# A change to a kernel

A Trainium2 kernel in raw Bass. Each change is traced through the code before it is run; then its result is given, and at the end why.

## The inputs

From the reference program:

~~~python
kernel_name = 'mk_gnn_preln_d1_gnn_r8_016087'
_drawn_inputs = setup_inputs
def setup_inputs(seed: int=0):
    np.random.seed(seed)
    _w = jnp.asarray
    def _rec_inputs():
        import jax
        import jax.numpy as jnp
        _gk = jax.random.key(seed)
        x = -0.000202 + 1 * jax.random.normal(jax.random.fold_in(_gk, 1), (6250, 128), jnp.float32)
        src = jax.random.randint(jax.random.fold_in(_gk, 2), (100000,), 0, 6250, jnp.int32)
        dst = jax.random.randint(jax.random.fold_in(_gk, 3), (100000,), 0, 6250, jnp.int32)
        _o = jnp.argsort(dst, stable=True)
        src = src[_o]
        dst = dst[_o]
        return (x, src, dst)
    x, src, dst = _rec_inputs()
    def _L0_gnn_setup():
        import jax, jax.numpy as jnp
        import numpy as np
        N_NODES = 6250
        N_EDGES = 75000
        D_IN = 128
        D_OUT = 128
        key = jax.random.key(seed)
        k1, k2, k3, k4 = jax.random.split(key, 4)
        x = jax.random.normal(k1, (N_NODES, D_IN), dtype=jnp.float32)
        edge_index = jax.random.randint(k2, (2, N_EDGES), 0, N_NODES, dtype=jnp.int64)
        W1 = jax.random.normal(k3, (2 * D_IN, D_OUT), dtype=jnp.float32) * (1.0 / np.sqrt(2 * D_IN))
        b1 = jnp.zeros((D_OUT,), dtype=jnp.float32)
        W2 = jax.random.normal(k4, (D_OUT, D_OUT), dtype=jnp.float32) * (1.0 / np.sqrt(D_OUT))
        b2 = jnp.zeros((D_OUT,), dtype=jnp.float32)
        return {'x': x, 'edge_index': edge_index, 'W1': W1, 'b1': b1, 'W2': W2, 'b2': b2}
    _L0_gnn_all = _L0_gnn_setup()
    _L0_gnn_in = {k: v for k, v in _L0_gnn_all.items() if k in ('W1', 'b1', 'W2', 'b2')}
    del _L0_gnn_all
    return {'x': x, 'src': src, 'dst': dst, 'L0_gnn_W1': _L0_gnn_in['W1'], 'L0_gnn_b1': _L0_gnn_in['b1'], 'L0_gnn_W2': _L0_gnn_in['W2'], 'L0_gnn_b2': _L0_gnn_in['b2']}
def setup_inputs(seed=0):
    import zlib
    import numpy as np
    out = dict(_drawn_inputs(seed))
    spreads = {'L0_gnn_b1': (0.0, 0.1), 'L0_gnn_b2': (0.0, 0.1)}
    factors = {}
    for name, (base, spread) in spreads.items():
        noise = np.random.default_rng([zlib.crc32(name.encode()), seed]).standard_normal(out[name].shape)
        drawn = base * np.exp(spread * noise) if base else spread * noise
        out[name] = jnp.asarray(drawn.astype(out[name].dtype))
    for name, factor in factors.items():
        out[name] = (out[name] * factor).astype(out[name].dtype)
    return out
~~~

## The kernel

This version passes the check below. Parts that the changes do not touch are left out, as marked.

~~~python
from contextlib import ExitStack
import concourse.bass as bass
from concourse import mybir
def gnn_kernel(nc, x, src, dst, w1, b1, w2, b2, out):
    f32, bf16, i32 = mybir.dt.float32, mybir.dt.bfloat16, mybir.dt.int32
    ALU, ACT, AX = mybir.AluOpType, mybir.ActivationFunctionType, mybir.AxisListType
    N, F = x.shape
    E = src.shape[0]
    P = 128
    GE = 512
    GT = GE // P
    NG = -(-E // GE)
    NJ = -(-E // P)
    FRONT = (NG * GT - NJ) * P
    FIRST_T = FRONT // P
    GR = 2
    RE = GR * GE
    R = -(-(E + FRONT) // RE)
    MT = RE // P
    E_TAIL = E + FRONT - (R - 1) * RE
    WN = 42
    KW = 3 * WN
    NP = 125
    NT = N // NP
    BT = 4
    NB = -(-NT // BT)
    NA = 112
    assert NP * NT == N and NG == R * GR and 0 < FRONT < GE and RE - GE < E_TAIL < RE and 96 < R <= P
    X_CUTS = [0, 1, 3, 6, 10, NB]
    NO_NODE = N
    WIDE_OFF = 1024.0
    NO_SCATTER = 20000.0
    PENALTY = -3.0e38
    EPS = 1e-5
    RING = 20
    AHEAD = 8
    QS = 3
    PS = 3
    RS = 4
    NRAW = 9
    NSTEP = NB + NRAW
    assert NRAW <= RING
    q_table = nc.dram_tensor("q_table", (N, F), f32, kind="Internal").ap()
    p_planes = nc.dram_tensor("p_planes", (N, 3, F), bf16, kind="Internal").ap()
    rows_dram = nc.dram_tensor("rows_dram", (R, GR * 2 * GE), bf16, kind="Internal").ap()
    p_table = nc.dram_tensor("p_table", (N + P, F), f32, kind="Internal").ap()
    p_index = nc.dram_tensor("p_index", (R, RE), i32, kind="Internal").ap()
    s_index = nc.dram_tensor("s_index", (R, RE), i32, kind="Internal").ap()
    wide_out = nc.dram_tensor("wide_out", (N, F), f32, kind="Internal").ap()
    ctx = ExitStack()
    with ctx:
        def sb(name, shape, dt):
            return ctx.enter_context(nc.sbuf_tensor(name, shape, dt))
        def sem(name):
            return ctx.enter_context(nc.semaphore(name))
        ident = sb("ident", [P, P], f32)
# ... lines 57 to 63 left out
        eps_col = sb("eps_col", [P, 1], f32)
        w1_sb = sb("w1_sb", [P, 2, F], f32)
        w1_diff = sb("w1_diff", [P, F], f32)
        w2_sb = sb("w2_sb", [P, F], f32)
        b1_col = sb("b1_col", [P, 1], f32)
        b2_rows = sb("b2_rows", [P, F], f32)
        x_sb = sb("x_sb", [NP, NT, F], f32)
        stats = sb("stats", [P, 2, BT, 6], f32)
        mean_var = sb("mean_var", [P, 2, BT, 2], f32)
        std = sb("std", [P, 2, BT], f32)
        rstd = sb("rstd", [P, 2, BT], f32)
        shift = sb("shift", [P, 2, BT], f32)
        hT_sb = sb("hT_sb", [P, NT, NP], f32)
# ... lines 77 to 79 left out
        src_row = sb("src_row", [R, RE], i32)
        src_row_f = sb("src_row_f", [R, RE], f32)
        dst_x = sb("dst_x", [R, RE + 2], i32)
        base_f = sb("base_f", [R, GR], f32)
        end_f = sb("end_f", [R, GR], f32)
        wide = sb("wide", [R, GR], f32)
        near_end = sb("near_end", [R, 1], i32)
        near_end_f = sb("near_end_f", [R, 1], f32)
        reaches = sb("reaches", [R, GR], f32)
        base_w = sb("base_w", [R, GR], f32)
        change = sb("change", [R, RE + 1], f32)
        rowpack = sb("rowpack", [R, GR, 2, GE], bf16)
        rel_last = sb("rel_last", [R, RE], f32)
        base_row = sb("base_row", [1, NG], i32)
        base_c = sb("base_c", [1, NG], i32)
        end_row = sb("end_row", [1, NG], i32)
        wide_row = sb("wide_row", [1, NG + 1], f32)
        any_wide_i = sb("any_wide_i", [1, 1], i32)
        idx_all = sb("idx_all", [P, R, MT], i32)
        rel_last_col = sb("rel_last_col", [P, R, MT], f32)
        G = sb("G", [P, RING, GT, F], f32)
        p_win = sb("p_win", [KW, AHEAD, F], bf16)
        rowbuf = sb("rowbuf", [P, AHEAD, 2, GE], bf16)
        x_win = sb("x_win", [WN, AHEAD, F], f32)
        onehot = sb("onehot", [KW, 2, GE], bf16)
        H = sb("H", [P, 2, GE], f32)
        S = sb("S", [P, 2, GE], f32)
        h_sb = S[:, :, :].rearrange("p k (t f) -> p k t f", f=F)
        L = sb("L", [P, 2, GT, WN], f32)
        ST = sb("ST", [P, 2, GT, F + 1], f32)
        t_win = sb("t_win", [WN, 2, F], f32)
        res = sb("res", [WN, RS, F], f32)
# ... lines 112 to 114 left out
        bank = [ctx.enter_context(nc.psum_tensor(f"bank{i}", [P, GE], f32)) for i in range(8)]
        hT_ps, q_ps, p_ps, col_ps = bank[0:2], bank[2:4], bank[4:6], bank[6:8]
        A_ps, M_ps, ST_ps, sel_ps = bank[0:2], bank[2], bank[3], bank[6:8]
        iota_free_ps = bank[4][:, 0:WN]
        S_ = {n: sem(n) for n in """
            dve_init pool_init ident_ready weights_in wdiff_ready src_in dst_in edges_memset base_in bias_in
            x_in0 x_in1 x_in2 x_in3 x_in4 x_copied
            sqrt_warm stats_done mv_done sqrt_done rstd_done shift_done h_dve h_act transp_done hT_done q_done q_evac raw_evac
            p_done p_hi p_sub p_mid p_lo
            src_f_dve src_f_act src_T idx_ready base_c_ready dve_row change_ready rows_ready rel_last_ready wide_ready
            rel_T rel_col_ready rows_stored anyw_ready dve_small
            px_done gi_done h_done m_done scan_done onehot_done tr_done st_evac L_done sel_done fin_done res_done
            out_stored released
            slow_v slow_store slow_idx slow_gather slow_scatter slow_zero slow_table slow_rows slow_raw raw_ready
            """.split()}
        gathered = [sem(f"gathered{c}") for c in range(RING)]
        win_in = [sem(f"win_in{c}") for c in range(AHEAD)]
        row_in = [sem(f"row_in{c}") for c in range(AHEAD)]
        xw_in = [sem(f"xw_in{c}") for c in range(AHEAD)]
        q_stored = [sem(f"q_stored{c}") for c in range(QS)]
        p_stored = [sem(f"p_stored{c}") for c in range(PS)]
        raw_in = [sem(f"raw_in{g}") for g in range(NRAW)]
        def wait(eng, name, value):
            if value > 0:
                eng.wait_ge(S_[name] if isinstance(name, str) else name, value)
        def tiles_of(b):
            return min(BT, NT - b * BT)
        def tiles_in(g):
            return range(FIRST_T if g == 0 else 0, GT)
        def tiles_gathered(g, slots=1):
            return sum(len(tiles_in(k)) for k in range(g % slots, g + 1, slots) if k >= NRAW)
        def uses(slots, c, n):
            return (n - c + slots - 1) // slots
        def q_table_stored(eng):
            for c in range(QS):
                eng.wait_ge(q_stored[c], 32 * uses(QS, c, NB))
        def p_planes_stored(eng):
            for c in range(PS):
                eng.wait_ge(p_stored[c], 32 * uses(PS, c, NB))
        def tiles_at(s):
            return range(tiles_of(s)) if s < NB else tiles_in(s - NB)
        def rows_at(s):
            return NP if s < NB else P
        def source(s, t):
            return x_sb[:, s * BT + t, :] if s < NB else G[:, s - NB, t, :]
        def dve_tiles(s):
            return [t for t in tiles_at(s) if t % 2 == 0]
        def act_tiles(s):
            return [t for t in tiles_at(s) if t % 2 == 1]
        block = ctx.enter_context(nc.Block())
        @block.sync
        def _(sp):
            x_nodes = x.rearrange("(p t) f -> p t f", t=NT)
            def load_x(k):
                t0, t1 = X_CUTS[k] * BT, min(X_CUTS[k + 1] * BT, NT)
                sp.dma_start(x_sb[0:NA, t0:t1, :], x_nodes[0:NA, t0:t1, :]).then_inc(S_[f"x_in{k}"], 16)
                sp.dma_start(x_sb[NA:NP, t0:t1, :], x_nodes[NA:NP, t0:t1, :]).then_inc(S_[f"x_in{k}"], 16)
            sp.wait_ge(S_["edges_memset"], 2)
            sp.dma_start(src_row[1:R - 1, :], src[RE - FRONT:E - E_TAIL].rearrange("(r e) -> r e", e=RE)).then_inc(S_["src_in"], 16)
            sp.dma_start(src_row[0:1, FRONT:RE], src[0:RE - FRONT].rearrange("(r e) -> r e", r=1)).then_inc(S_["src_in"], 16)
            sp.dma_start(src_row[R - 1:R, 0:E_TAIL], src[E - E_TAIL:E].rearrange("(r e) -> r e", r=1)).then_inc(S_["src_in"], 16)
            for k in range(5):
                load_x(k)
            q_nodes = q_table.rearrange("(p t) f -> p t f", t=NT)
            for b in range(NB):
                n, c = tiles_of(b), b % QS
                sp.wait_ge(S_["q_evac"], b + 1)
                rows = q_rows[:, c, 0:n * F].rearrange("p (t f) -> p t f", f=F)
                sp.dma_start(q_nodes[0:NA, b * BT:b * BT + n, :], rows[0:NA]).then_inc(q_stored[c], 16)
                sp.dma_start(q_nodes[NA:NP, b * BT:b * BT + n, :], rows[NA:NP]).then_inc(q_stored[c], 16)
            def load_row(g):
                c = g % AHEAD
                wait(sp, "scan_done", g - AHEAD + 1)
                wait(sp, "onehot_done", g - AHEAD + 1)
                sp.dma_start(rowbuf[:, c, :, :].rearrange("p a e -> p (a e)"),
                             bass.AP(rows_dram.tensor, g * 2 * GE, [[0, P], [1, 2 * GE]])).then_inc(row_in[c], 16)
            sp.wait_ge(S_["rows_ready"], 2)
            sp.dma_start(rows_dram[:, :], rowpack[:, :, :, :].rearrange("r u a e -> r (u a e)")).then_inc(S_["rows_stored"], 16)
            plane_nodes = p_planes.rearrange("(p t) a f -> p (t a f)", t=NT)
            for b in range(NB):
                n, c = tiles_of(b), b % PS
                sp.wait_ge(S_["p_hi"], b + 1)
                sp.wait_ge(S_["p_mid"], b + 1)
                sp.wait_ge(S_["p_lo"], b + 1)
                cols = slice(b * BT * 3 * F, (b * BT + n) * 3 * F)
                rows = p_part[:, c, 0:n, :, :].rearrange("p t a f -> p (t a f)")
                sp.dma_start(plane_nodes[0:NA, cols], rows[0:NA]).then_inc(p_stored[c], 16)
                sp.dma_start(plane_nodes[NA:NP, cols], rows[NA:NP]).then_inc(p_stored[c], 16)
                if b == 1:
                    sp.wait_ge(S_["rows_stored"], 16)
                if 1 <= b <= AHEAD:
                    load_row(b - 1)
            def load_windows(g):
                c = g % AHEAD
                base = sp.value_load(base_c[0:1, g:g + 1], min_val=0, max_val=N - WN)
                wait(sp, "px_done", g - AHEAD + 1)
                sp.dma_start(p_win[:, c, :], p_planes[bass.ds(base, WN), :, :].rearrange("n a f -> (n a) f")).then_inc(win_in[c], 16)
                wait(sp, "res_done", g - AHEAD + 1)
                if g < NG - 1:
                    sp.dma_start(x_win[:, c, :], x[bass.ds(base, WN), :]).then_inc(xw_in[c], 16)
            p_planes_stored(sp)
            sp.wait_ge(S_["base_c_ready"], 1)
            for g in range(AHEAD):
                load_windows(g)
            for g in range(AHEAD, NG):
                load_row(g)
                load_windows(g)
            base = sp.value_load(base_c[0:1, NG - 1:NG], min_val=0, max_val=N - WN)
            sp.wait_ge(S_["out_stored"], 16 * (NG - 1))
            sp.dma_start(x_win[:, (NG - 1) % AHEAD, :], out[bass.ds(base, WN), :]).then_inc(xw_in[(NG - 1) % AHEAD], 16)
            sp.wait_ge(S_["out_stored"], 16 * NG)
        @block.gpsimd
        def _(pool):
            pool.memset(zeros[:, :], 0.0).then_inc(S_["pool_init"], 1)
            pool.memset(ident[:, :], 0.0).then_inc(S_["pool_init"], 1)
            pool.iota(iota_part_i[:, :], pattern=[[0, 1]], base=0, channel_multiplier=1).then_inc(S_["pool_init"], 1)
            pool.iota(iota_free_i[:, :], pattern=[[1, WN]], base=1, channel_multiplier=0).then_inc(S_["pool_init"], 1)
            pool.wait_ge(S_["pool_init"], 2)
            pool.affine_select(out=ident[:, :], in_=ident[:, :], compare_op=ALU.not_equal, fill=1.0, base=0,
                               pattern=[[-1, P]], channel_multiplier=1).then_inc(S_["ident_ready"], 1)
            def idx_of(j):
                return bass.IndirectOffsetOnAxis(ap=idx_all[:, j // MT, j % MT:j % MT + 1], axis=0)
            pool.wait_ge(S_["idx_ready"], 1)
            for g in range(NRAW):
                if g == 1:
                    pool.wait_ge(S_["idx_ready"], 2)
                for t in tiles_in(g):
                    pool.indirect_dma_start(G[:, g, t, :], None, x[:, :], idx_of(g * GT + t)).then_inc(raw_in[g], 16)
            pool.wait_ge(S_["anyw_ready"], 1)
            any_wide = pool.value_load(any_wide_i[0:1, 0:1], min_val=0, max_val=1)
            q_table_stored(pool)
            def gather(g, signal):
                c = g % RING
                wait(pool, "gi_done", g - RING + 1)
                for t in tiles_in(g):
                    pool.indirect_dma_start(G[:, c, t, :], None, q_table[:, :], idx_of(g * GT + t)).then_inc(signal, 16)
            def flat(table):
                return table.rearrange("n f -> (n f)").rearrange("(a e) -> a e", a=160)
            def slow_setup():
                v = [0]
                def chain(instruction):
                    v[0] += 1
                    instruction.then_inc(S_["slow_v"], 1)
                    pool.wait_ge(S_["slow_v"], v[0])
                for table in (wide_out, p_table[0:N, :]):
                    pool.dma_start(table.rearrange("(p a) f -> p a f", p=NT),
                                   zeros[0:NT, :].rearrange("p (a f) -> p a f", a=1).to_broadcast([NT, NP, F])
                                   ).then_inc(S_["slow_zero"], 16)
                pool.dma_start(p_table[N:N + P, :], zeros[:, :]).then_inc(S_["slow_zero"], 16)
                pool.wait_ge(S_["slow_zero"], 48)
                p_planes_stored(pool)
                for a in range(3):
                    pool.dma_start(p_table[0:N, :].rearrange("(p t) f -> p t f", t=NT), p_planes[:, a, :].rearrange("(p t) f -> p t f", t=NT), accum_op=ALU.add, max_dma_last_dim=4000
                                   ).then_inc(S_["slow_table"], 16)
                    pool.wait_ge(S_["slow_table"], 16 * (a + 1))
                pool.wait_ge(S_["rel_T"], 2)
                pool.wait_ge(S_["rel_last_ready"], 1)
                pool.wait_ge(S_["src_T"], 2)
                d, a = src_row_f, src_row
                by_group = lambda t: t[:, :].rearrange("r (u e) -> r u e", u=GR)
                spread = wide[:, :].rearrange("r (u o) -> r u o", o=1).to_broadcast([R, GR, GE])
                last = change[:, 1:RE + 1]
                chain(pool.tensor_copy(d[:, :], dst_x[:, 1:RE + 1]))
                chain(pool.tensor_scalar(d[:, :], d[:, :], -float(NO_NODE), None, ALU.add))
                chain(pool.tensor_tensor(by_group(d), by_group(d), spread, ALU.mult))
                chain(pool.tensor_scalar(a[:, :], d[:, :], float(NO_NODE), None, ALU.add))
                pool.dma_start(p_index[:, :], a[:, :]).then_inc(S_["slow_store"], 16)
                pool.wait_ge(S_["slow_store"], 16)
                chain(pool.tensor_copy(d[:, :], dst_x[:, 1:RE + 1]))
                chain(pool.tensor_scalar(d[:, :], d[:, :], -NO_SCATTER, None, ALU.add))
                chain(pool.tensor_tensor(by_group(d), by_group(d), spread, ALU.mult))
                chain(pool.tensor_tensor(d[:, :], d[:, :], last, ALU.mult))
                chain(pool.tensor_scalar(a[:, :], d[:, :], NO_SCATTER, None, ALU.add))
                pool.dma_start(s_index[:, :], a[:, :]).then_inc(S_["slow_store"], 16)
                pool.wait_ge(S_["slow_store"], 32)
                pool.wait_ge(S_["bias_in"], 48)
            p_cols = p_index.rearrange("r (m p) -> p r m", p=P)
            s_cols = s_index.rearrange("r (m p) -> p r m", p=P)
            def slow_gather(g):
# ... lines 294 to 299 left out
                else:
                    gather(g, S_["slow_gather"])
                    pool.wait_ge(S_["slow_gather"], 16 * tiles_gathered(g))
                pool.wait_ge(S_["slow_idx"], 16 * (g + 1))
                signal = S_["slow_raw"] if g < NRAW else gathered[g % RING]
                for t in tiles_in(g):
                    pool.indirect_dma_start(G[:, g % RING, t, :], None, p_table[:, :],
                                            bass.IndirectOffsetOnAxis(ap=idx_p[:, t:t + 1], axis=0),
                                            compute_op=ALU.add).then_inc(signal, 16)
                if g < NRAW:
                    pool.wait_ge(S_["slow_raw"], 16 * sum(len(tiles_in(k)) for k in range(g + 1)))
                    pool.sem_inc(S_["raw_ready"], 1)
                else:
                    pool.wait_ge(gathered[g % RING], 16 * tiles_gathered(g, RING))
            def slow_scatter(g):
                r, m = g // GR, (g % GR) * GT
# ... lines 316 to 318 left out
                pool.wait_ge(S_["slow_store"], 32 + 16 * (g + 1))
                pool.wait_ge(S_["st_evac"], g + 1)
                pool.tensor_tensor(wide_rows[:, :, :], ST[:, g % 2, :, 0:F],
                                   b2_rows[:, :].rearrange("p (o f) -> p o f", o=1).to_broadcast([P, GT, F]),
# ... lines 323 to 330 left out
            with pool.If(any_wide > 0):
# ... lines 332 to 337 left out
                slow_scatter(NG - 1)
                pool.wait_ge(S_["out_stored"], 16 * NG)
                pool.dma_start(flat(out), flat(wide_out), accum_op=ALU.add, max_dma_last_dim=4000).then_inc(S_["slow_zero"], 16)
                pool.wait_ge(S_["slow_zero"], 64)
            with pool.Else():
                pool.sem_inc(S_["released"], NG)
                pool.sem_inc(S_["raw_ready"], NRAW)
                for g in range(NRAW, NG):
                    gather(g, gathered[g % RING])
        @block.scalar
        def _(act):
            act.dma_start(w1_sb[:, :, :], w1.rearrange("(a k) f -> k a f", a=2)).then_inc(S_["weights_in"], 16)
            act.wait_ge(S_["edges_memset"], 4)
            dst_rows = bass.AP(dst.tensor, RE - FRONT - 1, [[RE, R - 2], [1, RE + 2]])
            act.dma_start(dst_x[1:R - 1, :], dst_rows).then_inc(S_["dst_in"], 16)
            act.dma_start(dst_x[0:1, FRONT + 1:RE + 2], dst[0:RE - FRONT + 1].rearrange("(r e) -> r e", r=1)).then_inc(S_["dst_in"], 16)
            act.dma_start(dst_x[R - 1:R, 0:E_TAIL + 1], dst[E - E_TAIL - 1:E].rearrange("(r e) -> r e", r=1)).then_inc(S_["dst_in"], 16)
            act.wait_ge(S_["dve_init"], 1)
            act.activation(std[:, 0, 0:1], eps_col[:, :], ACT.Sqrt).then_inc(S_["sqrt_warm"], 1)
            act.wait_ge(S_["sqrt_warm"], 1)
            def small_loads():
                act.dma_start(w2_sb[:, :], w2).then_inc(S_["bias_in"], 16)
                act.dma_start(b2_rows[:, :], bass.AP(b2.tensor, 0, [[0, P], [1, F]])).then_inc(S_["bias_in"], 16)
                with nc.allow_non_contiguous_dma(reason="one number of each group or row"):
                    act.dma_start(b1_col[:, :], b1.rearrange("(k a) -> k a", a=1)).then_inc(S_["bias_in"], 16)
                    act.dma_start(base_row[:, 1:NG], bass.AP(dst.tensor, GE - FRONT, [[GE * NG, 1], [GE, NG - 1]])).then_inc(S_["base_in"], 16)
                    act.dma_start(end_row[:, 0:NG - 1], bass.AP(dst.tensor, GE - FRONT - 1, [[GE * NG, 1], [GE, NG - 1]])).then_inc(S_["base_in"], 16)
                    act.dma_start(near_end[:, :], bass.AP(dst.tensor, (NG - 2) * GE - FRONT, [[0, R], [1, 1]])).then_inc(S_["dst_in"], 16)
            def copy_x():
                as_rows = lambda t: t.rearrange("n f -> (n f)").rearrange("(a e) -> a e", a=160)
                act.dma_start(as_rows(out), as_rows(x)).then_inc(S_["x_copied"], 16)
            def indices():
                act.wait_ge(S_["src_in"], 48)
                act.activation(src_row_f[:, RE // 2:RE], src_row[:, RE // 2:RE], ACT.Copy).then_inc(S_["src_f_act"], 1)
                for half in range(2):
                    act.wait_ge(S_["src_T"], half + 1)
                    act.activation(idx_all[:, :, half * MT // 2:(half + 1) * MT // 2],
                                   col_ps[half][:, 0:R * MT // 2].rearrange("p (m r) -> p r m", r=R),
                                   ACT.Copy).then_inc(S_["idx_ready"], 1)
            def normalise(s):
                k, n, ts = s % 2, rows_at(s), tiles_at(s)
                act.wait_ge(S_["mv_done"], s + 1)
                wait(act, "shift_done", s - 1)
                act.activation(std[0:n, k, ts.start:ts.stop], mean_var[0:n, k, ts.start:ts.stop, 1], ACT.Sqrt,
                               bias=eps_col[0:n, :]).then_inc(S_["sqrt_done"], 1)
            def scale(s):
                k, n = s % 2, rows_at(s)
                act.wait_ge(S_["shift_done"], s + 1)
                wait(act, "transp_done", s - 1)
                for t in act_tiles(s):
                    i = act.activation(h_sb[0:n, k, t, :], source(s, t), ACT.Identity, bias=shift[0:n, k, t:t + 1],
                                       scale=rstd[0:n, k, t:t + 1])
                i.then_inc(S_["h_act"], 1)
            def relu(s):
                k, ts = s % 2, tiles_at(s)
                act.wait_ge(S_["transp_done"], s + 1)
                if s < NB:
                    act.activation(hT_sb[:, s * BT:s * BT + len(ts), :].rearrange("p t n -> p (t n)"), hT_ps[k][:, 0:len(ts) * NP],
                                   ACT.Relu).then_inc(S_["hT_done"], 1)
                else:
                    wait(act, "q_done", s - 1)
                    act.activation(H[:, k, ts.start * P:ts.stop * P], hT_ps[k][:, ts.start * P:ts.stop * P], ACT.Relu
                                   ).then_inc(S_["hT_done"], 1)
            def q_out(s):
                k, ts = s % 2, tiles_at(s)
                act.wait_ge(S_["q_done"], s + 1)
                if s < NB:
                    c = s % QS
                    wait(act, q_stored[c], 32 * (s // QS))
                    act.activation(q_rows[:, c, 0:len(ts) * F], q_ps[k][0:NP, 0:len(ts) * F], ACT.Copy).then_inc(S_["q_evac"], 1)
                else:
                    act.activation(G[:, s - NB, ts.start:ts.stop, :],
                                   q_ps[k][:, ts.start * F:ts.stop * F].rearrange("p (t f) -> p t f", f=F),
                                   ACT.Copy).then_inc(S_["raw_evac"], 1)
# ... lines 412 to 438 left out
            def hidden(g):
                act.wait_ge(S_["gi_done"], g + 1)
                wait(act, "m_done", g - 1)
                act.activation(H[:, g % 2, :], A_ps[g % 2][:, :], ACT.Relu, bias=b1_col[:, :]).then_inc(S_["h_done"], 1)
            def evacuate(g):
                act.wait_ge(S_["tr_done"], g + 1)
                wait(act, "sel_done", g - 1)
                wait(act, "released", g - 1)
                act.activation(ST[:, g % 2, :, 0:F], ST_ps[:, :].rearrange("p (t f) -> p t f", f=F),
                               ACT.Copy).then_inc(S_["st_evac"], 1)
            def store_window(g):
                base = act.value_load(base_c[0:1, g:g + 1], min_val=0, max_val=N - WN)
                act.wait_ge(S_["res_done"], g + 1)
                wait(act, "out_stored", 16 * g)
                act.dma_start(out[bass.ds(base, WN), :], res[:, g % RS, :]).then_inc(S_["out_stored"], 16)
            act.wait_ge(S_["base_c_ready"], 1)
            act.wait_ge(S_["x_copied"], 16)
            for s in range(NG + 2):
                if s < NG:
                    hidden(s)
                if 1 <= s <= NG:
                    evacuate(s - 1)
                if s >= 2:
                    store_window(s - 2)
        @block.tensor
        def _(pe):
            pe.wait_ge(S_["ident_ready"], 1)
            def columns(rows, half, name):
                for m in range(half * MT // 2, (half + 1) * MT // 2):
                    i = pe.transpose(col_ps[half][:, m % (MT // 2) * R:(m % (MT // 2) + 1) * R],
                                     rows[:, m * P:(m + 1) * P], ident[0:R, 0:R])
                i.then_inc(S_[name], 1)
# ... lines 471 to 507 left out
            columns(rel_last, 1, "rel_T")
            pe.wait_ge(S_["q_evac"], NB)
            pe.wait_ge(S_["raw_evac"], NRAW)
            pe.wait_ge(S_["p_hi"], NB)
            pe.wait_ge(S_["p_sub"], NB)
            pe.wait_ge(S_["rel_col_ready"], 2)
            pe.wait_ge(S_["bias_in"], 48)
            def broadcast_p(g):
                pe.wait_ge(win_in[g % AHEAD], 16 * (g // AHEAD + 1))
                pe.wait_ge(S_["onehot_done"], g + 1)
                wait(pe, "h_done", g - 1)
                pe.matmul(A_ps[g % 2][:, :], p_win[:, g % AHEAD, :], onehot[:, g % 2, :], start=True, stop=False
                          ).then_inc(S_["px_done"], 1)
            def add_q(g):
                if g < NRAW:
                    pe.wait_ge(S_["raw_ready"], g + 1)
                else:
                    pe.wait_ge(gathered[g % RING], 16 * tiles_gathered(g, RING))
                for t in tiles_in(g):
                    i = pe.matmul(A_ps[g % 2][:, t * P:(t + 1) * P], G[:, g % RING, t, :], ident[:, :], start=False, stop=(t == GT - 1))
                i.then_inc(S_["gi_done"], 1)
            def messages(g):
                pe.wait_ge(S_["h_done"], g + 1)
                wait(pe, "scan_done", g)
                pe.matmul(M_ps[:, :], w2_sb[:, :], H[:, g % 2, :], start=True, stop=True).then_inc(S_["m_done"], 1)
            def turn(g):
                pe.wait_ge(S_["scan_done"], g + 1)
                wait(pe, "st_evac", g)
                for t in range(GT):
                    i = pe.transpose(ST_ps[:, t * P:(t + 1) * P], S[:, g % 2, t * P:(t + 1) * P], ident[:, :])
                i.then_inc(S_["tr_done"], 1)
            def select(g):
                pe.wait_ge(S_["st_evac"], g + 1)
                pe.wait_ge(S_["L_done"], g + 1)
                wait(pe, "fin_done", g - 1)
                for t in range(GT):
                    i = pe.matmul(sel_ps[g % 2][0:WN, 0:F + 1], L[:, g % 2, t, :], ST[:, g % 2, t, :],
                                  start=(t == 0), stop=(t == GT - 1))
                i.then_inc(S_["sel_done"], 1)
            broadcast_p(0)
            for s in range(NG + 1):
                if s < NG:
                    add_q(s)
                if s >= 1:
                    turn(s - 1)
                if s + 1 < NG:
                    broadcast_p(s + 1)
                if s < NG:
                    messages(s)
                if s >= 1:
                    select(s - 1)
        @block.vector
        def _(dve):
            dve.memset(src_row[96:R, E_TAIL:RE], 0).then_inc(S_["edges_memset"], 1)
            dve.memset(src_row[0:1, 0:FRONT], 0).then_inc(S_["edges_memset"], 1)
            dve.memset(dst_x[96:R, :], NO_NODE).then_inc(S_["edges_memset"], 1)
            dve.memset(dst_x[0:1, 0:FRONT + 1], -1).then_inc(S_["edges_memset"], 1)
            dve.memset(eps_col[:, :], EPS).then_inc(S_["dve_init"], 1)
            dve.memset(base_row[:, 0:1], 0).then_inc(S_["edges_memset"], 1)
            dve.memset(end_row[:, NG - 1:NG], N - 1).then_inc(S_["edges_memset"], 1)
            dve.memset(ST[:, :, :, F:F + 1], 1.0).then_inc(S_["dve_init"], 1)
            dve.wait_ge(S_["pool_init"], 4)
            dve.tensor_copy(iota_part[:, :], iota_part_i[:, :]).then_inc(S_["dve_init"], 1)
            dve.tensor_copy(iota_free1[:, :], iota_free_i[:, :]).then_inc(S_["dve_init"], 1)
            dve.wait_ge(S_["dve_init"], 4)
            dve.tensor_scalar(thirds[:, :], iota_free1[:, :], 3.0, iota_part[:, 0:1], ALU.mult, ALU.is_le).then_inc(S_["dve_init"], 1)
            dve.wait_ge(S_["dve_init"], 5)
            dve.reduce_sum(iota_win[:, :], thirds[:, :], AX.X).then_inc(S_["dve_init"], 1)
            dve.wait_ge(S_["src_in"], 48)
            dve.tensor_copy(src_row_f[:, 0:RE // 2], src_row[:, 0:RE // 2]).then_inc(S_["src_f_dve"], 1)
            def row_statistics(s):
                k, n = s % 2, rows_at(s)
                if s in X_CUTS[0:5]:
                    dve.wait_ge(S_[f"x_in{X_CUTS.index(s)}"], 32)
                if s >= NB:
                    dve.wait_ge(raw_in[s - NB], 16 * len(tiles_at(s)))
                wait(dve, "mv_done", s - 1)
                for t in tiles_at(s):
                    i = dve.bn_stats(stats[0:n, k, t, :], source(s, t))
                i.then_inc(S_["stats_done"], 1)
# ... lines 588 to 590 left out
                dve.tensor_scalar(base_c[:, :], base_row[:, :], float(N - WN), None, ALU.min).then_inc(S_["base_c_ready"], 1)
                dve.wait_ge(S_["base_c_ready"], 1)
                dve.tensor_tensor(wide_row[:, 0:NG], end_row[:, :], base_c[:, :], ALU.subtract).then_inc(S_["dve_small"], 1)
                dve.wait_ge(S_["dve_small"], 1)
                dve.tensor_scalar(wide_row[:, 0:NG], wide_row[:, 0:NG], float(WN) - 0.5, None, ALU.is_ge)
                dve.tensor_scalar(wide_row[:, NG:NG + 1], base_row[:, NG - 2:NG - 1], N - WN + 0.5, None, ALU.is_ge).then_inc(S_["dve_small"], 1)
# ... lines 597 to 599 left out
            for s in range(NSTEP):
# ... lines 601 to 612 left out
                dve.scalar_tensor_tensor(shift[0:n, k, ts.start:ts.stop], mean_var[0:n, k, ts.start:ts.stop, 0], -1.0,
                                         rstd[0:n, k, ts.start:ts.stop], ALU.mult, ALU.mult).then_inc(S_["shift_done"], 1)
                wait(dve, "transp_done", s - 1)
                for t in dve_tiles(s):
# ... lines 617 to 621 left out
                if s == 2:
                    dve.wait_ge(S_["weights_in"], 16)
                    dve.tensor_tensor(w1_diff[:, :], w1_sb[:, 0, :], w1_sb[:, 1, :], ALU.subtract).then_inc(S_["wdiff_ready"], 1)
            by_group = dst_x[:, 1:RE + 1].rearrange("r (u e) -> r u e", u=GR)
            spread = lambda t: t[:, :].rearrange("r (u o) -> r u o", o=1).to_broadcast([R, GR, GE])
            dve.wait_ge(S_["dst_in"], 64)
            dve.tensor_scalar(base_f[:, :], by_group[:, :, 0], float(N - WN), 0.0, ALU.min, ALU.max)
            dve.tensor_scalar(near_end_f[:, :], near_end[:, :], N - WN + 0.5, None, ALU.is_ge)
            dve.tensor_scalar(end_f[:, :], by_group[:, :, GE - 1], float(N - 1), None, ALU.min).then_inc(S_["dve_row"], 1)
            dve.wait_ge(S_["dve_row"], 1)
            dve.tensor_scalar(reaches[:, :], end_f[:, :], N - WN - 0.5, near_end_f[:, 0:1], ALU.is_ge, ALU.mult)
            dve.tensor_tensor(wide[:, :], end_f[:, :], base_f[:, :], ALU.subtract).then_inc(S_["dve_row"], 1)
            dve.wait_ge(S_["dve_row"], 2)
            dve.scalar_tensor_tensor(wide[:, :], wide[:, :], float(WN) - 0.5, reaches[:, :], ALU.is_ge, ALU.max).then_inc(S_["dve_row"], 1)
            dve.wait_ge(S_["dve_row"], 3)
            dve.scalar_tensor_tensor(base_w[:, :], wide[:, :], -WIDE_OFF, base_f[:, :], ALU.mult, ALU.add).then_inc(S_["dve_row"], 1)
            dve.wait_ge(S_["dve_row"], 4)
            dve.scalar_tensor_tensor(rowpack[:, :, 0, :], by_group, float(N - 1), spread(base_w), ALU.min, ALU.subtract
                                     ).then_inc(S_["rows_ready"], 1)
            dve.tensor_tensor(change[:, :], dst_x[:, 0:RE + 1], dst_x[:, 1:RE + 2], ALU.not_equal).then_inc(S_["change_ready"], 1)
            dve.wait_ge(S_["change_ready"], 1)
            dve.tensor_scalar(rowpack[:, :, 1, :], change[:, 0:RE].rearrange("r (u e) -> r u e", u=GR), PENALTY, None, ALU.mult
                              ).then_inc(S_["rows_ready"], 1)
            dve.wait_ge(S_["rows_ready"], 2)
            dve.scalar_tensor_tensor(rel_last[:, :].rearrange("r (u e) -> r u e", u=GR), rowpack[:, :, 0, :], 1.0,
                                     change[:, 1:RE + 1].rearrange("r (u e) -> r u e", u=GR), ALU.add, ALU.mult
# ... lines 648 to 663 left out
            def one_hot(g):
                dve.wait_ge(row_in[g % AHEAD], 16 * (g // AHEAD + 1))
                wait(dve, "px_done", g - 1)
                dve.tensor_scalar(onehot[:, g % 2, :], rowbuf[0:KW, g % AHEAD, 0, :], iota_win[0:KW, 0:1], None,
                                  ALU.is_equal).then_inc(S_["onehot_done"], 1)
            def select_columns(g):
                r, m = g // GR, (g % GR) * GT
                wait(dve, "sel_done", g - 1)
                dve.tensor_tensor(L[:, g % 2, :, :],
                                  iota_free_ps.rearrange("p (o w) -> p o w", o=1).to_broadcast([P, GT, WN]),
                                  rel_last_col[:, r, m:m + GT].rearrange("p (t o) -> p t o", o=1).to_broadcast([P, GT, WN]),
                                  ALU.is_equal).then_inc(S_["L_done"], 1)
            def scan(g):
                k = g % 2
                dve.wait_ge(S_["m_done"], g + 1)
                wait(dve, "tr_done", g - 1)
                wait(dve, "scan_done", g)
                initial = 0.0 if g == 0 else S[:, 1 - k, GE - 1:GE]
                dve.tensor_tensor_scan(S[:, k, :], rowbuf[:, g % AHEAD, 1, :], M_ps[:, :], initial, ALU.add, ALU.max
                                       ).then_inc(S_["scan_done"], 1)
            def finish(g):
                k = g % 2
                dve.wait_ge(S_["sel_done"], g + 1)
                dve.wait_ge(xw_in[g % AHEAD], 16 * (g // AHEAD + 1))
                dve.scalar_tensor_tensor(t_win[:, k, :], b2_rows[0:WN, :], sel_ps[k][0:WN, F:F + 1], sel_ps[k][0:WN, 0:F],
                                         ALU.mult, ALU.add).then_inc(S_["fin_done"], 1)
                dve.wait_ge(S_["fin_done"], g + 1)
                wait(dve, "out_stored", 16 * (g - RS + 1))
                dve.tensor_tensor(res[:, g % RS, :], t_win[:, k, :], x_win[:, g % AHEAD, :], ALU.add).then_inc(S_["res_done"], 1)
            one_hot(0)
            one_hot(1)
            for s in range(NG + 1):
                if s < NG:
                    select_columns(s)
                    scan(s)
                if s + 2 < NG:
                    one_hot(s + 2)
                if s >= 1:
                    finish(s - 1)
_INS = ['x', 'src', 'dst', 'L0_gnn_W1', 'L0_gnn_b1', 'L0_gnn_W2', 'L0_gnn_b2']
def kernel(**inputs):
    import numpy as _np
    import concourse.bacc as _bacc
    from concourse import mybir as _mybir
    from concourse.bass_utils import run_bass_kernel_spmd as _run
    nc = _bacc.Bacc("TRN2", target_bir_lowering=False, num_devices=1)
    arrays, args = {}, []
    for name in _INS:
        a = _np.ascontiguousarray(inputs[name])
        arrays[f"in_{name}_dram"] = a
        args.append(nc.dram_tensor(f"in_{name}_dram", a.shape, _mybir.dt.from_np(a.dtype), kind="ExternalInput").ap())
    shape = inputs["x"].shape
    args.append(nc.dram_tensor("out_0_dram", shape, _mybir.dt.float32, kind="ExternalOutput").ap())
    gnn_kernel(nc, *args)
    r = _run(nc, [arrays], core_ids=[0])
    return r.results[0]["out_0_dram"]
~~~

## The check

Each version is built for the chip and then run in the instruction-level simulator with its race detector on. The run must end, and the outputs must be finite and agree with the reference within bounds. A version can fail by a data race, a semaphore race, a deadlock, NaN or inf, wrong values, a read of memory that it has not written, or a refusal by the build. The simulator fills memory that was never written with NaN and refuses most reads of bytes that still belong to an earlier tile.

## Change 1, to the kernel above

~~~diff
--- before.py
+++ after.py
@@ -32,14 +32,17 @@
     NO_SCATTER = 20000.0
     PENALTY = -3.0e38
     EPS = 1e-5
-    RING = 20
+    GRING = 19
+    XRING = NT // GT
+    RING = GRING + XRING
     AHEAD = 8
     QS = 3
     PS = 3
     RS = 4
-    NRAW = 9
+    NRAW = 11
     NSTEP = NB + NRAW
-    assert NRAW <= RING
+    assert NRAW <= GRING
+    NFIRST = 4
     q_table = nc.dram_tensor("q_table", (N, F), f32, kind="Internal").ap()
     p_planes = nc.dram_tensor("p_planes", (N, 3, F), bf16, kind="Internal").ap()
     rows_dram = nc.dram_tensor("rows_dram", (R, GR * 2 * GE), bf16, kind="Internal").ap()
@@ -67,7 +70,7 @@
         w2_sb = sb("w2_sb", [P, F], f32)
         b1_col = sb("b1_col", [P, 1], f32)
         b2_rows = sb("b2_rows", [P, F], f32)
-        x_sb = sb("x_sb", [NP, NT, F], f32)
+        x_sb = sb("x_sb", [P, NT, F], f32)
         stats = sb("stats", [P, 2, BT, 6], f32)
         mean_var = sb("mean_var", [P, 2, BT, 2], f32)
         std = sb("std", [P, 2, BT], f32)
@@ -83,8 +86,13 @@
         base_f = sb("base_f", [R, GR], f32)
         end_f = sb("end_f", [R, GR], f32)
         wide = sb("wide", [R, GR], f32)
-        near_end = sb("near_end", [R, 1], i32)
+        last_bases = sb("last_bases", [P, 2], i32)
+        last_bases_f = sb("last_bases_f", [P, 2], f32)
+        last_step = sb("last_step", [P, 1], f32)
         near_end_f = sb("near_end_f", [R, 1], f32)
+        rel_fits = sb("rel_fits", [P, GT], f32)
+        rel_merge = sb("rel_merge", [P, GT], f32)
+        L_merge = sb("L_merge", [P, GT, WN], f32)
         reaches = sb("reaches", [R, GR], f32)
         base_w = sb("base_w", [R, GR], f32)
         change = sb("change", [R, RE + 1], f32)
@@ -95,9 +103,10 @@
         end_row = sb("end_row", [1, NG], i32)
         wide_row = sb("wide_row", [1, NG + 1], f32)
         any_wide_i = sb("any_wide_i", [1, 1], i32)
+        idx_first = sb("idx_first", [P, NFIRST], i32)
         idx_all = sb("idx_all", [P, R, MT], i32)
         rel_last_col = sb("rel_last_col", [P, R, MT], f32)
-        G = sb("G", [P, RING, GT, F], f32)
+        G = sb("G", [P, GRING, GT, F], f32)
         p_win = sb("p_win", [KW, AHEAD, F], bf16)
         rowbuf = sb("rowbuf", [P, AHEAD, 2, GE], bf16)
         x_win = sb("x_win", [WN, AHEAD, F], f32)
@@ -121,9 +130,9 @@
             x_in0 x_in1 x_in2 x_in3 x_in4 x_copied
             sqrt_warm stats_done mv_done sqrt_done rstd_done shift_done h_dve h_act transp_done hT_done q_done q_evac raw_evac
             p_done p_hi p_sub p_mid p_lo
-            src_f_dve src_f_act src_T idx_ready base_c_ready dve_row change_ready rows_ready rel_last_ready wide_ready
+            first_in src_f_dve src_f_act src_T idx_ready base_c_ready dve_row change_ready rows_ready rel_last_ready wide_ready
             rel_T rel_col_ready rows_stored anyw_ready dve_small
-            px_done gi_done h_done m_done scan_done onehot_done tr_done st_evac L_done sel_done fin_done res_done
+            px_done gi_done h_done m_done scan_done onehot_done tr_done st_evac L_done L_merge_done sel_done fin_done res_done
             out_stored released
             slow_v slow_store slow_idx slow_gather slow_scatter slow_zero slow_table slow_rows slow_raw raw_ready
             """.split()}
@@ -156,11 +165,19 @@
         def rows_at(s):
             return NP if s < NB else P
         def source(s, t):
-            return x_sb[:, s * BT + t, :] if s < NB else G[:, s - NB, t, :]
+            return x_sb[0:NP, s * BT + t, :] if s < NB else G[:, s - NB, t, :]
         def dve_tiles(s):
             return [t for t in tiles_at(s) if t % 2 == 0]
         def act_tiles(s):
             return [t for t in tiles_at(s) if t % 2 == 1]
+        def edge_rows(g, t):
+            c = g % RING
+            return G[:, c, t, :] if c < GRING else x_sb[:, (c - GRING) * GT + t, :]
+        def store_window(eng, g):
+            base = eng.value_load(base_c[0:1, g:g + 1], min_val=0, max_val=N - WN)
+            eng.wait_ge(S_["res_done"], g + 1)
+            wait(eng, "out_stored", 16 * g)
+            eng.dma_start(out[bass.ds(base, WN), :], res[:, g % RS, :]).then_inc(S_["out_stored"], 16)
         block = ctx.enter_context(nc.Block())
         @block.sync
         def _(sp):
@@ -210,8 +227,7 @@
                 wait(sp, "px_done", g - AHEAD + 1)
                 sp.dma_start(p_win[:, c, :], p_planes[bass.ds(base, WN), :, :].rearrange("n a f -> (n a) f")).then_inc(win_in[c], 16)
                 wait(sp, "res_done", g - AHEAD + 1)
-                if g < NG - 1:
-                    sp.dma_start(x_win[:, c, :], x[bass.ds(base, WN), :]).then_inc(xw_in[c], 16)
+                sp.dma_start(x_win[:, c, :], x[bass.ds(base, WN), :]).then_inc(xw_in[c], 16)
             p_planes_stored(sp)
             sp.wait_ge(S_["base_c_ready"], 1)
             for g in range(AHEAD):
@@ -219,9 +235,8 @@
             for g in range(AHEAD, NG):
                 load_row(g)
                 load_windows(g)
-            base = sp.value_load(base_c[0:1, NG - 1:NG], min_val=0, max_val=N - WN)
-            sp.wait_ge(S_["out_stored"], 16 * (NG - 1))
-            sp.dma_start(x_win[:, (NG - 1) % AHEAD, :], out[bass.ds(base, WN), :]).then_inc(xw_in[(NG - 1) % AHEAD], 16)
+            store_window(sp, NG - 2)
+            store_window(sp, NG - 1)
             sp.wait_ge(S_["out_stored"], 16 * NG)
         @block.gpsimd
         def _(pool):
@@ -234,12 +249,17 @@
                                pattern=[[-1, P]], channel_multiplier=1).then_inc(S_["ident_ready"], 1)
             def idx_of(j):
                 return bass.IndirectOffsetOnAxis(ap=idx_all[:, j // MT, j % MT:j % MT + 1], axis=0)
-            pool.wait_ge(S_["idx_ready"], 1)
+            def first_idx(k):
+                return bass.IndirectOffsetOnAxis(ap=idx_first[:, k:k + 1], axis=0)
             for g in range(NRAW):
-                if g == 1:
-                    pool.wait_ge(S_["idx_ready"], 2)
                 for t in tiles_in(g):
-                    pool.indirect_dma_start(G[:, g, t, :], None, x[:, :], idx_of(g * GT + t)).then_inc(raw_in[g], 16)
+                    k = g * GT + t - FIRST_T
+                    if k < NFIRST and k % 2 == 0:
+                        pool.wait_ge(S_["first_in"], 16 * (k // 2 + 1))
+                    if k == NFIRST:
+                        pool.wait_ge(S_["idx_ready"], 2)
+                    pool.indirect_dma_start(G[:, g, t, :], None, x[:, :], first_idx(k) if k < NFIRST else idx_of(g * GT + t)
+                                            ).then_inc(raw_in[g], 16)
             pool.wait_ge(S_["anyw_ready"], 1)
             any_wide = pool.value_load(any_wide_i[0:1, 0:1], min_val=0, max_val=1)
             q_table_stored(pool)
@@ -247,7 +267,7 @@
                 c = g % RING
                 wait(pool, "gi_done", g - RING + 1)
                 for t in tiles_in(g):
-                    pool.indirect_dma_start(G[:, c, t, :], None, q_table[:, :], idx_of(g * GT + t)).then_inc(signal, 16)
+                    pool.indirect_dma_start(edge_rows(g, t), None, q_table[:, :], idx_of(g * GT + t)).then_inc(signal, 16)
             def flat(table):
                 return table.rearrange("n f -> (n f)").rearrange("(a e) -> a e", a=160)
             def slow_setup():
@@ -303,7 +323,7 @@
                 pool.wait_ge(S_["slow_idx"], 16 * (g + 1))
                 signal = S_["slow_raw"] if g < NRAW else gathered[g % RING]
                 for t in tiles_in(g):
-                    pool.indirect_dma_start(G[:, g % RING, t, :], None, p_table[:, :],
+                    pool.indirect_dma_start(edge_rows(g, t), None, p_table[:, :],
                                             bass.IndirectOffsetOnAxis(ap=idx_p[:, t:t + 1], axis=0),
                                             compute_op=ALU.add).then_inc(signal, 16)
                 if g < NRAW:
@@ -346,6 +366,9 @@
                     gather(g, gathered[g % RING])
         @block.scalar
         def _(act):
+            with nc.allow_non_contiguous_dma(reason="an index per partition"):
+                for k in range(0, NFIRST, 2):
+                    act.dma_start(idx_first[:, k:k + 2], src[k * P:(k + 2) * P].rearrange("(t p) -> p t", p=P)).then_inc(S_["first_in"], 16)
             act.dma_start(w1_sb[:, :, :], w1.rearrange("(a k) f -> k a f", a=2)).then_inc(S_["weights_in"], 16)
             act.wait_ge(S_["edges_memset"], 4)
             dst_rows = bass.AP(dst.tensor, RE - FRONT - 1, [[RE, R - 2], [1, RE + 2]])
@@ -362,7 +385,7 @@
                     act.dma_start(b1_col[:, :], b1.rearrange("(k a) -> k a", a=1)).then_inc(S_["bias_in"], 16)
                     act.dma_start(base_row[:, 1:NG], bass.AP(dst.tensor, GE - FRONT, [[GE * NG, 1], [GE, NG - 1]])).then_inc(S_["base_in"], 16)
                     act.dma_start(end_row[:, 0:NG - 1], bass.AP(dst.tensor, GE - FRONT - 1, [[GE * NG, 1], [GE, NG - 1]])).then_inc(S_["base_in"], 16)
-                    act.dma_start(near_end[:, :], bass.AP(dst.tensor, (NG - 2) * GE - FRONT, [[0, R], [1, 1]])).then_inc(S_["dst_in"], 16)
+                    act.dma_start(last_bases[:, :], bass.AP(dst.tensor, (NG - 2) * GE - FRONT, [[0, P], [GE, 2]])).then_inc(S_["dst_in"], 16)
             def copy_x():
                 as_rows = lambda t: t.rearrange("n f -> (n f)").rearrange("(a e) -> a e", a=160)
                 act.dma_start(as_rows(out), as_rows(x)).then_inc(S_["x_copied"], 16)
@@ -446,20 +469,15 @@
                 wait(act, "released", g - 1)
                 act.activation(ST[:, g % 2, :, 0:F], ST_ps[:, :].rearrange("p (t f) -> p t f", f=F),
                                ACT.Copy).then_inc(S_["st_evac"], 1)
-            def store_window(g):
-                base = act.value_load(base_c[0:1, g:g + 1], min_val=0, max_val=N - WN)
-                act.wait_ge(S_["res_done"], g + 1)
-                wait(act, "out_stored", 16 * g)
-                act.dma_start(out[bass.ds(base, WN), :], res[:, g % RS, :]).then_inc(S_["out_stored"], 16)
             act.wait_ge(S_["base_c_ready"], 1)
             act.wait_ge(S_["x_copied"], 16)
-            for s in range(NG + 2):
+            for s in range(NG + 1):
                 if s < NG:
                     hidden(s)
-                if 1 <= s <= NG:
+                if s >= 1:
                     evacuate(s - 1)
-                if s >= 2:
-                    store_window(s - 2)
+                if 2 <= s < NG:
+                    store_window(act, s - 2)
         @block.tensor
         def _(pe):
             pe.wait_ge(S_["ident_ready"], 1)
@@ -524,7 +542,7 @@
                 else:
                     pe.wait_ge(gathered[g % RING], 16 * tiles_gathered(g, RING))
                 for t in tiles_in(g):
-                    i = pe.matmul(A_ps[g % 2][:, t * P:(t + 1) * P], G[:, g % RING, t, :], ident[:, :], start=False, stop=(t == GT - 1))
+                    i = pe.matmul(A_ps[g % 2][:, t * P:(t + 1) * P], edge_rows(g, t), ident[:, :], start=False, stop=(t == GT - 1))
                 i.then_inc(S_["gi_done"], 1)
             def messages(g):
                 pe.wait_ge(S_["h_done"], g + 1)
@@ -542,8 +560,14 @@
                 wait(pe, "fin_done", g - 1)
                 for t in range(GT):
                     i = pe.matmul(sel_ps[g % 2][0:WN, 0:F + 1], L[:, g % 2, t, :], ST[:, g % 2, t, :],
-                                  start=(t == 0), stop=(t == GT - 1))
+                                  start=(t == 0 and g < NG - 1), stop=(t == GT - 1))
                 i.then_inc(S_["sel_done"], 1)
+            def select_again():
+                g = NG - 2
+                pe.wait_ge(S_["L_merge_done"], 1)
+                wait(pe, "fin_done", g)
+                for t in range(GT):
+                    pe.matmul(sel_ps[(g + 1) % 2][0:WN, 0:F + 1], L_merge[:, t, :], ST[:, g % 2, t, :], start=(t == 0), stop=False)
             broadcast_p(0)
             for s in range(NG + 1):
                 if s < NG:
@@ -556,6 +580,8 @@
                     messages(s)
                 if s >= 1:
                     select(s - 1)
+                if s == NG - 1:
+                    select_again()
         @block.vector
         def _(dve):
             dve.memset(src_row[96:R, E_TAIL:RE], 0).then_inc(S_["edges_memset"], 1)
@@ -626,7 +652,7 @@
             spread = lambda t: t[:, :].rearrange("r (u o) -> r u o", o=1).to_broadcast([R, GR, GE])
             dve.wait_ge(S_["dst_in"], 64)
             dve.tensor_scalar(base_f[:, :], by_group[:, :, 0], float(N - WN), 0.0, ALU.min, ALU.max)
-            dve.tensor_scalar(near_end_f[:, :], near_end[:, :], N - WN + 0.5, None, ALU.is_ge)
+            dve.tensor_scalar(near_end_f[:, :], last_bases[0:R, 0:1], N - WN + 0.5, None, ALU.is_ge)
             dve.tensor_scalar(end_f[:, :], by_group[:, :, GE - 1], float(N - 1), None, ALU.min).then_inc(S_["dve_row"], 1)
             dve.wait_ge(S_["dve_row"], 1)
             dve.tensor_scalar(reaches[:, :], end_f[:, :], N - WN - 0.5, near_end_f[:, 0:1], ALU.is_ge, ALU.mult)
@@ -690,6 +716,21 @@
                 dve.wait_ge(S_["fin_done"], g + 1)
                 wait(dve, "out_stored", 16 * (g - RS + 1))
                 dve.tensor_tensor(res[:, g % RS, :], t_win[:, k, :], x_win[:, g % AHEAD, :], ALU.add).then_inc(S_["res_done"], 1)
+            def merge_columns():
+                r, m = (NG - 2) // GR, ((NG - 2) % GR) * GT
+                rel = rel_last_col[:, r, m:m + GT]
+                dve.tensor_scalar(last_bases_f[:, :], last_bases[:, :], float(N - WN), None, ALU.min).then_inc(S_["dve_small"], 1)
+                dve.tensor_scalar(rel_fits[:, :], rel, float(WN) + 0.5, None, ALU.is_le).then_inc(S_["dve_small"], 1)
+                dve.wait_ge(S_["dve_small"], 4)
+                dve.tensor_tensor(last_step[:, :], last_bases_f[:, 1:2], last_bases_f[:, 0:1], ALU.subtract).then_inc(S_["dve_small"], 1)
+                dve.tensor_tensor(rel_fits[:, :], rel_fits[:, :], rel, ALU.mult).then_inc(S_["dve_small"], 1)
+                dve.wait_ge(S_["dve_small"], 6)
+                dve.tensor_scalar(rel_merge[:, :], rel_fits[:, :], last_step[:, 0:1], None, ALU.subtract).then_inc(S_["dve_small"], 1)
+                dve.wait_ge(S_["dve_small"], 7)
+                dve.tensor_tensor(L_merge[:, :, :],
+                                  iota_free_ps.rearrange("p (o w) -> p o w", o=1).to_broadcast([P, GT, WN]),
+                                  rel_merge[:, :].rearrange("p (t o) -> p t o", o=1).to_broadcast([P, GT, WN]),
+                                  ALU.is_equal).then_inc(S_["L_merge_done"], 1)
             one_hot(0)
             one_hot(1)
             for s in range(NG + 1):
@@ -700,6 +741,8 @@
                     one_hot(s + 2)
                 if s >= 1:
                     finish(s - 1)
+                if s == NG // 2:
+                    merge_columns()
 _INS = ['x', 'src', 'dst', 'L0_gnn_W1', 'L0_gnn_b1', 'L0_gnn_W2', 'L0_gnn_b2']
 def kernel(**inputs):
     import numpy as _np
~~~

### Trace

1. The diff in order.
   - Constants: GRING=19, XRING=12, RING=31, NRAW=11, NFIRST=4.
   - x_sb grows to 128 rows, and G shrinks to 19 slots.
   - New buffers are last_bases, last_bases_f, last_step, rel_fits, rel_merge, L_merge and idx_first; near_end goes.
   - New semaphores are first_in and L_merge_done.
   - `source` reads x_sb[0:NP], and `edge_rows` maps slots 19..30 onto x_sb.
   - `store_window` takes an engine. SP stores windows NG-2 and NG-1, and x_win for NG-1 comes from x.
   - Pool takes the indices of its first four tiles from idx_first.
   - ACT loads idx_first and last_bases, and its loop is shorter.
   - PE gains `select_again` into sel_ps, and `select(NG-1)` loses its start.
   - DVE gains `merge_columns`.

2. Constants by hand: NG=196, FRONT=256, FIRST_T=2, R=98, MT=8, NT=50, NB=13, E_TAIL=928. G loses 2048 B per partition. The new tensors add under 800 B, and x_sb keeps 25600 B per partition, so space falls. Semaphores number 75 named plus 31+8+8+8+3+3+11=72, which makes 147.

3. Could a gather into x_sb overwrite rows still being normalised? Group 19 is the first with c≥19 and writes x_sb tiles 0..3; group 30 writes tiles 44..47. `wait(pool, "gi_done", g - RING + 1)` is absent for g≤29. Before any of these, Pool runs `q_table_stored(pool)`, which needs all 13 stores. Each store waits q_evac, which waits q_done, which rests on hT_done, transp_done and the h tiles that read x_sb. The PE lines of that chain are left out, but the values can only come that way. Rows 125..127 get no x load, yet the gather writes all 128 rows before add_q reads them. This holds.

4. Ring reuse: group 31 takes slot 0 and waits gi_done≥1, after group 0. Group 50 takes slot 19 and waits gi_done≥20. Group 195 takes slot 9 and waits gi_done≥165, and the previous user was 164. `tiles_gathered(31, 31)` counts k=31 only, since k=0 is below NRAW: 4 tiles, 64. For group 50 it counts 19 and 50: 128. The slot semaphore has one group in flight at a time. Raw groups 0..10 all map into G, and PE waits raw_evac at 11, one per raw step.

5. Index values of the first tiles: g=0, t=2 gives k=0; t=3 gives k=1; g=1, t=0 and 1 give k=2 and 3; g=1, t=2 gives k=4 and waits idx_ready≥2. Tile j=2 holds edges 0..127, and `src[k * P:(k + 2) * P].rearrange("(t p) -> p t", p=P)` puts src[0:128] in column 0. The values agree, and j=6 onward uses idx_all with both halves ready.

6. The semaphore behind those columns: does `first_in` at 16 prove the first DMA? ACT issues, with nothing between them, `act.dma_start(idx_first[:, k:k + 2], ...).then_inc(S_["first_in"], 16)` for k=0 and k=2. Both are in flight on one semaphore, whose final value is 32. Pool waits `pool.wait_ge(S_["first_in"], 16 * (k // 2 + 1))`, so 16 at k=0, then gathers with columns 0 and 1. The Trainium skill's "DMA: Bandwidth & Descriptors" page says that a DMA's 16 increments come from engines which finish independently. Two DMAs in flight on one semaphore can therefore fill an intermediate count before the first has landed. Twelve increments of the first and four of the second reach 16. Being on one ACT queue does not help, because completion there is not FIFO. Pool has no other wait before that gather. The value 16 can be met by different sets of increments, and idx_first[:, 0:2] can still be partly unwritten when it is read.

7. Is the pattern closed anywhere in time? Pool's earlier waits are only `pool_init` at 2. ACT does not wait on first_in between the loads. The k=2 wait at 32 is a full total and is sound, but it comes after two gathers have been issued. The other printed shared totals differ: src_in is waited at 48, dst_in at 64 and bias_in at 48, each its total. out_stored has intermediate waits, but each store first waits for 16*g. The new one alone waits at a part of two unordered DMAs.

8. Window stores: ACT's last is s=195, storing window 193. SP's `store_window(sp, 194)` waits out_stored≥16*194, after windows 0..193, and window 195 waits 16*195. Every store remains serial across the two queues. The x copy to out precedes them through ACT's x_copied wait. `finish(195)` needs out_stored≥16*192, supplied by ACT, so no cycle forms. xw_in[3] keeps its count, since the extra x load replaces the load from out.

9. Merge arithmetic: last_bases reads dst at 99072 and 99584, inside 100000. Step = clamped base(195) − clamped base(194). A fitting last edge has rel 1..42, and rel minus step hits columns 1..42 only for nodes in the last window. Others are zero minus step, at most 0, and match nothing. If group 194's base lies past N−WN, the near_end term makes the groups that reach the last window wide, so they go through wide_out. The row for NG-2 is r=97, m=0, with 4 columns.

10. DVE counts: group_bases is partly left out. Its printed part increments dve_small twice, which makes the waits at 4, 6 and 7 exact if the unseen lines add none. The operands are SBUF and one PSUM input, legal for VectorE. last_bases is covered by dst_in at 64.

11. PSUM accumulation: select_again at s=195 writes sel_ps[1] with start on t=0, after fin_done≥194, which covers finish(193), the bank's last reader. ST[:, 0] for group 194 was awaited by select(194), and no later evacuation reuses it. At s=196 select(195) adds to the same bank with start false and no other matmul starts there, so the bits survive. sel_done 196 follows all eight matmuls in order, and the ones column adds the bias count correctly.

12. Weighing: the ring reuse of x_sb looked the riskiest access and is closed by `q_table_stored(pool)`. The last-window merge holds as well. What stays open is the wait for 16 on first_in with two 16-increment DMAs outstanding, met at Pool's very first gather. Stale indices could follow from it, but the ambiguous wait is itself the first thing a race detector would meet. The forecast is a semaphore race; some chance remains that the simulator treats the two loads on one queue as ordered.

Verdict before the run: it fails with a semaphore race (chance of passing: 22 in 100).

### Result

The version failed with a semaphore race.

~~~text
SemaphoreRace: Pool (I-4894) waits for semaphore $134 first_in >= 16, which can be met by Activation (I-16719) (incremented it to 16) and also by Activation (I-16720) (incremented it to 32): on hardware the wait may pass after either.
~~~

## Trying a fix

Step 6 found this fault: Pool's wait for first_in >= 16 is met by either Activation load, I-16719 or I-16720, the message's 16 and 32. Each index pair needs its own semaphore, waited at its full 16, which keeps the early start that waiting for 32 would lose.

~~~diff
--- before.py
+++ after.py
@@ -131,5 +131,5 @@
             sqrt_warm stats_done mv_done sqrt_done rstd_done shift_done h_dve h_act transp_done hT_done q_done q_evac raw_evac
             p_done p_hi p_sub p_mid p_lo
-            first_in src_f_dve src_f_act src_T idx_ready base_c_ready dve_row change_ready rows_ready rel_last_ready wide_ready
+            first_in0 first_in1 src_f_dve src_f_act src_T idx_ready base_c_ready dve_row change_ready rows_ready rel_last_ready wide_ready
             rel_T rel_col_ready rows_stored anyw_ready dve_small
             px_done gi_done h_done m_done scan_done onehot_done tr_done st_evac L_done L_merge_done sel_done fin_done res_done
@@ -256,5 +256,5 @@
                     k = g * GT + t - FIRST_T
                     if k < NFIRST and k % 2 == 0:
-                        pool.wait_ge(S_["first_in"], 16 * (k // 2 + 1))
+                        pool.wait_ge(S_[f"first_in{k // 2}"], 16)
                     if k == NFIRST:
                         pool.wait_ge(S_["idx_ready"], 2)
@@ -369,5 +369,5 @@
             with nc.allow_non_contiguous_dma(reason="an index per partition"):
                 for k in range(0, NFIRST, 2):
-                    act.dma_start(idx_first[:, k:k + 2], src[k * P:(k + 2) * P].rearrange("(t p) -> p t", p=P)).then_inc(S_["first_in"], 16)
+                    act.dma_start(idx_first[:, k:k + 2], src[k * P:(k + 2) * P].rearrange("(t p) -> p t", p=P)).then_inc(S_[f"first_in{k // 2}"], 16)
             act.dma_start(w1_sb[:, :, :], w1.rearrange("(a k) f -> k a f", a=2)).then_inc(S_["weights_in"], 16)
             act.wait_ge(S_["edges_memset"], 4)
~~~

With NFIRST at 4, the loads at k=0 and k=2 signal first_in0 and first_in1. Each semaphore receives only 16, so each wait proves its own two columns. The semaphore count rises from 147 to 148, and no buffer grows. The remaining risk is a fault hidden by the early stop, in the x_sb ring, the final window merge or the unseen dve_small lines; their printed counts and orders agree. Chance of passing: 87 in 100.

The patched version passed the check.

The run confirms in the simulator, not on a chip, that the patch cures the fault: each wait now counts one load's full increment. It gives up nothing of the change, and the first gathers still precede the wait for `idx_ready`. The try overstates that waiting for 32 "would lose" the early start: that wait would add only the second load, and would still come before `idx_ready`. No other printed place needs mending.

## Why change 1 failed

The Trainium skill's page "DMA: Bandwidth & Descriptors" decides it: a DMA's increments come from engines that finish independently, and completion is not FIFO per issuing engine. Before the change, Pool's first gather took its indices from `idx_all` after `pool.wait_ge(S_["idx_ready"], 1)`, and no load filled them directly. By that page a chip could be harmed too: columns not yet landed could send the gather to wrong rows or an invalid address.

The trace in hindsight. The forecast was right, by the right cause, which step 6 decided.

One step has a false number. Step 3 says the gi_done wait is "absent for g≤29". With RING=31, `g - RING + 1` is 0 at g=30, and `wait` tests `value > 0`, so it is absent for g≤30. Step 6 says that Pool "has no other wait before that gather"; `pool.wait_ge(S_["pool_init"], 2)` stands before it, as step 7 says, but it orders nothing against the loads of `idx_first`.

The result settles the doubt in step 12 whether the simulator would take the two loads as ordered: it does not. The patched version keeps the x_sb ring and the window merge and passes, which agrees with steps 3, 4, 8, 9 and 11 in the simulator only. Steps 3 and 10 rested partly on left-out lines, the PE ones and those of `group_bases`.

To carry over. When several DMAs increment one semaphore and a wait counts only part of the total, check each increment that the wait does not count. It is safe when it is ordered after the wait, or after the increments that the wait counts, as when the later DMA is issued only after a wait for the earlier one's full increment. Where it is ordered after neither, the intermediate count does not show which DMA has landed, even when one engine's queue issues them all.
